# A change to a kernel

A Trainium2 kernel in raw Bass. Each change is traced through the code before it is run; then its result is given, and at the end why.

## The inputs

From the reference program:

~~~python
kernel_name = 'mk_metaformer_d1_conv_nchw128_r2_5d9802'
~~~

The reference program's inputs, by name, type and shape:

~~~text
x: float32 [4, 64, 32, 32]
L0_conv_wq: float32 [64, 64]
L0_conv_wk: float32 [64, 64]
L0_conv_wv: float32 [64, 64]
L0_conv_rel_x: float32 [4, 7]
L0_conv_rel_y: float32 [4, 7]
L0_ffn_ffn_w1: float32 [33, 19, 64, 256]
L0_ffn_ffn_b1: float32 [33, 19, 256]
L0_ffn_ffn_w2: float32 [33, 19, 256, 64]
L0_ffn_ffn_b2: float32 [33, 19, 64]
L0_ffn_wq: float32 [33, 19, 64, 64]
L0_ffn_wk: float32 [33, 19, 64, 64]
L0_ffn_wv: float32 [33, 19, 64, 64]
L0_ffn_wo: float32 [33, 19, 64, 64]
L0_ffn_attn_mask: bool [33, 19]
L0_ffn_ffn_mask: bool [33, 19]
~~~

## The kernel

This version passes the check below. Parts that the changes do not touch are left out, as marked.

~~~python
from contextlib import ExitStack
import concourse.bass as bass
from concourse import mybir
F32 = mybir.dt.float32
F32R = mybir.dt.float32r
I32 = mybir.dt.int32
U32 = mybir.dt.uint32
U8 = mybir.dt.uint8
ALU = mybir.AluOpType
ACT = mybir.ActivationFunctionType
X = mybir.AxisListType.X
P = 128
C = 64
HH, WW = 32, 32
NPOS = HH * WW
COLS = 2 * NPOS
KS, PAD = 7, 3
HP, WP = HH + 2 * PAD, WW + 2 * PAD
BR, BC = 8, 16
KR, KC = BR + KS - 1, BC + KS - 1
NKEY = KR * KC
NCH, CH = 3, 103
NPAIR = 16
XROW, YROW = 64, 96
TX, TY = 32 + KC - 1, 32 + KR - 1
NB, NOPS, HID = 33, 19, 256
NTILE = 16
NT = 2 * NTILE
# ... lines 29 to 37 stand in the diff
        def sb(name, shape, dt=F32):
            return ctx.enter_context(nc.sbuf_tensor(name, shape, dt))
        def sem(name):
            return ctx.enter_context(nc.semaphore(name))
        ps = ctx.enter_context(nc.psum_tensor("ps", [P, 8, 512], F32))
        eye = sb("eye", [P, P])
# ... lines 44 to 55 left out
        osum = tabs[:, 0:COLS]
# ... lines 57 to 60 left out
        xc = sb("xc", [P, COLS])
        sq = sb("sq", [P, COLS])
        h2 = sb("h2", [P, COLS])
        arena = sb("arena", [P, 2 * 2 * NKC * 512])
# ... lines 65 to 68 left out
        prt = arena.rearrange("p (a b c q) -> p a b c q", a=2, b=2, c=NKC)
# ... lines 70 to 81 left out
        ahead_i = sb("ahead_i", [NOPS, NB + 1], I32)
        table = sb("table", [1, NOPS * (NB + 1)], I32)
# ... lines 84 to 89 stand in the diff
        g_st = sb("g_st", [P, 2, 2, NPOS], F32R)
        h_f, g_f = h_st.bitcast(F32), g_st.bitcast(F32)
# ... lines 92 to 119 stand in the diff
                eng.alloc_register(f"{name}_{k}")
                for k in "op entry step cur last stride am fm n_att n_ffn event".split())
            for reg in (n_att, n_ffn, event, cur):
                eng.reg_mov(reg, 0)
            def sections():
                return eng.snap(n_att, min_val=0, max_val=NB) + eng.snap(n_ffn, min_val=0, max_val=NB)
            def load_next():
                eng.wait_ge(S["table_loaded"], 16)
                eng.wait_ge(S["decided"], sections() + 1)
                eng.sem_inc(S["passed"], 1)
                eng.load(op, idx8[0:1, 0:1])
                at = (eng.snap(op, min_val=0, max_val=NOPS - 1) * (NB + 1)
                      + eng.snap(cur, min_val=0, max_val=NB))
                eng.load(entry, table[0:1, bass.ds(at, 1)])
                eng.sem_inc(S["info_read"], 1)
# ... lines 135 to 152 left out
            def run(attention, feed_forward):
                eng.reg_mov(last, step)
                with eng.Fori(step, NB, stride):
                    run_event(attention, feed_forward)
                    eng.reg_alu(stride, step, last, op=ALU.subtract)
                    eng.reg_mov(last, step)
# ... lines 159 to 181 left out
            def attention(a, f, ev, row):
                sp.wait_ge(S["fold_d"], a + 1)
                sp.dma_start(wa[:], attn_pack[bass.ds(row, 1)].rearrange("o c k d -> (o c) k d")
                             ).then_inc(S["aw_loaded"], 16)
            def feed_forward(a, f, ev, row):
                sp.wait_ge(S["ffn_done"], f + 1)
                for h in range(2):
                    sp.dma_start(w1d[C * h:C * h + C, :],
                                 ffn_w1[bass.ds(row, 1)].rearrange("o c k -> (o c) k")
                                 ).then_inc(S["fw_loaded"], 16)
                sp.dma_start(w2p[:], ffn_pack[bass.ds(row, 1)].rearrange("o p k -> (o p) k")
                             ).then_inc(S["fw_loaded"], 16)
# ... lines 194 to 199 left out
                sp.sem_inc(S["passed"], 1)
# ... lines 201 to 205 left out
        def _(pool):
# ... lines 207 to 216 left out
            def stage(b2, hb, xb, p, early=False):
# ... lines 218 to 224 left out
                for h in range(2):
                    src = q_aug[:, bass.ds(2 * h + b2, 1), bass.ds(BR * hb, BR), BC * xb:BC * xb + BC]
                    ins = nc.gpsimd.tensor_tensor(
                        q_st[:, xb, h, :].rearrange("p (a r c) -> p a r c", a=1, c=BC), src,
                        ones_c[:].unsqueeze(2).unsqueeze(3).broadcast_to([P, 1, BR, BC]), ALU.mult)
                ins.then_inc(S["q_staged"], 1)
                if not early:
                    pool.wait_ge(S["v_turned"], p - 1)
                src = v_pad[:, bass.ds(b2, 1), bass.ds(BR * hb, KR), BC * xb:BC * xb + KC]
# ... lines 234 to 243 left out
            with pool.Fori(2, 8) as r:
                b2 = pool.snap(r // 4)
                hb = pool.snap(r % 4)
                for xb in range(2):
                    stage(b2, hb, xb, 2 * r + xb)
            def add_up(j):
# ... lines 250 to 271 stand in the diff
                nc.tensor.matmul(ps[:, j, :], centre_w[:], x2f[:, j * 512:j * 512 + 512],
                                 start=True, stop=True).then_inc(S["centred"], 1)
# ... lines 274 to 280 stand in the diff
                mm.then_inc(S["var_ready"], 1)
            def spread(k, j):
                pe.wait_ge(S["inv_ready"], 4 * k + j + 1)
                for odd in range(2):
                    for r in range(2):
                        mm = nc.tensor.matmul(ps[:, 4 + 2 * (j % 2) + r, P * odd:P * odd + P],
                                              spread_w[C * r:C * r + C, odd, :],
                                              sq[C * r:C * r + C, j * 512:j * 512 + P], start=True, stop=True)
                mm.then_inc(S["spread_ready"], 1)
# ... lines 290 to 293 left out
            for h in range(2):
                mm = nc.tensor.matmul(ps[C * h:C * h + C, 7, 0:TX + TY], wq_nat[:], rel_tab[:],
                                      start=True, stop=True)
            mm.then_inc(S["tab_ready"], 1)
# ... lines 298 to 415 left out
            def turn_row(bank, src=h2):
                nc.tensor.transpose(ps[0:1, bank, 0:P], src[:, 0:1], eye[:]).then_inc(S["row_turned"], 1)
# ... lines 418 to 423 left out
            pe.wait_ge(S["decided"], 1)
# ... lines 425 to 434 left out
            load_next, run, sections = routing(pe)
            load_next()
            variance(1, 3)
# ... lines 438 to 462 stand in the diff
                    mm.then_inc(S["vo_ready"], 1)
                def tile_scores(n):
# ... lines 465 to 472 stand in the diff
                        for part in range(2):
                            mm = nc.tensor.matmul(ps[:, 2 * h + c, :], g_st[:, b2, h, q0:q0 + P],
                                                  h_st[:, b2, h, part, c * 512:c * 512 + 512],
                                                  start=(part == 0), stop=(part == 1))
                    mm.then_inc(S["s_ready"], 1)
                def tile_turn(n):
                    pe.wait_ge(S["s_prob"], base + n + 1)
                    if n == 0:
                        pe.wait_ge(S["vo_copied"], 3 * a + 1)
                    else:
                        pe.wait_ge(S["s_pt"], base + n)
                    for c in range(NKC):
# ... lines 485 to 581 stand in the diff
        @block.scalar
        def _(act):
            def load_table(func):
                nc.scalar.activation(spare[:, 0:1], eps_c[:, 0:1], func)
            def square(k, j):
                act.wait_ge(S["centred"], 4 * k + j + 1)
                nc.scalar.activation(sq[:, j * 512:j * 512 + 512], ps[:, j, :],
                                     ACT.Square).then_inc(S["squared"], 1)
                nc.scalar.copy(xc[:, j * 512:j * 512 + 512], ps[:, j, :]).then_inc(S["centre_copied"], 1)
            def root(k, j):
                act.wait_ge(S["var_ready"], 4 * k + j + 1)
                nc.scalar.activation(sq[:, j * 512:j * 512 + P], ps[:, 4 + 2 * (j % 2), 0:P], ACT.Sqrt,
                                     bias=eps_c[:, k:k + 1]).then_inc(S["std_ready"], 1)
            act.dma_start(wq_nat[:], w_q).then_inc(S["t_loaded"], 16)
            act.dma_start(rel_tab[:], bias_tables).then_inc(S["t_loaded"], 16)
            act.dma_start(eye[:], ident).then_inc(S["eye_loaded"], 16)
# ... lines 598 to 647 left out
            def copy_turned(pp, p, early=False):
# ... lines 649 to 651 left out
                for h in range(2):
                    ins = nc.scalar.copy(prob_t[0:CH, pp, h, :, :],
                                         ps[0:CH, 4 + h, 0:NCH * P].rearrange("p (c q) -> p c q", c=NCH))
                ins.then_inc(S["pt_copied"], 1)
# ... lines 656 to 671 left out
            root(1, 1)
            square(1, 3)
# ... lines 674 to 699 stand in the diff
                                   ps[C * h:C * h + C, GBANK[2 * b2 + c], :]
                                   ).then_inc(S["g_high"], 1)
                def copy_values(i, b2, c0, bank, banks):
                    act.wait_ge(S["vo_ready"], 3 * a + i + 1)
                    nc.scalar.copy(vk[:, b2, c0:c0 + 4 * banks, :],
                                   ps[:, bank:bank + banks, :].rearrange("p b (c d) -> p (b c) d", c=4)
                                   ).then_inc(S["vo_copied"], 1)
                def exps(n):
                    act.wait_ge(S["s_negmax"], base + n + 1)
                    if n >= 2:
                        act.wait_ge(S["s_turned"], base + n - 1)
                    nc.scalar.activation(pr[:, n % 2, :], ps[:, 2 * (n % 2):2 * (n % 2) + 2, :],
# ... lines 712 to 742 stand in the diff
                    act.wait_ge(S["s_turned"], base + n + 1)
                    if n % 8 == 0 and n >= 16:
                        act.wait_ge(S["s_pv"], 4 * a + n // 8 - 1)
                    q0 = (n // 2 % 4) * P
                    nc.scalar.copy(prt[:, n // 8 % 2, n % 2, :, q0:q0 + P],
                                   ps[:, 4:6, :].rearrange("p b (c q) -> p (b c) q", c=4)
                                   ).then_inc(S["s_pt"], 1)
# ... lines 750 to 783 stand in the diff
            nc.vector.memset(idle_in[:], 0.0).then_inc(S["idle_set"], 1)
            nc.vector.memset(eps_c[:, 0:1], LN_C_EPS)
            nc.vector.memset(eps_c[:, 1:2], LN_T_EPS).then_inc(S["eps_set"], 1)
            dve.sem_inc(S["fold_d"], 1)
            dve.sem_inc(S["ffn_done"], 1)
            dve.wait_ge(S["mean_loaded"], 16)
            dve.wait_ge(S["eye_loaded"], 16)
            nc.vector.tensor_tensor(centre_w[:], eye[:], mean_w[:, 0:P], ALU.subtract).then_inc(S["centre_ready"], 1)
            def make_table():
                steps = [0]
                def step(ins):
                    steps[0] += 1
                    ins.then_inc(S["dve_step"], 1)
# ... lines 797 to 806 left out
                by, at = 1, 0
                while by < NB:
                    step(nc.vector.tensor_tensor(ahead[:, 1 - at, 0:NB], ahead[:, at, 0:NB],
                                                 ahead[:, at, by:by + NB], ALU.min))
                    by, at = 2 * by, 1 - at
                nc.vector.tensor_copy(ahead_i[:], ahead[:, at, 0:NB + 1]).then_inc(S["table_ready"], 1)
            def inverse(k, j):
# ... lines 814 to 826 stand in the diff
            scale(0, 1)
            inverse(0, 2)
            inverse(0, 3)
# ... lines 830 to 835 stand in the diff
                for h in range(2):
                    at = C * by_row + 32 * h
                    if not by_row:
                        dst = q_aug[XROW:XROW + 32, 2 * h:2 * h + 2, :, 8 * k:8 * k + 8].rearrange(
                            "p a r w -> p w a r")
                    else:
                        dst = q_aug[YROW:YROW + 32, 2 * h:2 * h + 2, 8 * k:8 * k + 8, :].rearrange(
                            "p a r w -> p r a w")
                    nc.vector.tensor_tensor(
                        dst, ps[at:at + 32, BBANK[k], :].rearrange("p (w a r) -> p w a r", w=8, a=2),
                        masks_xy[at:at + 32, 8 * k:8 * k + 8].unsqueeze(2).unsqueeze(3)
                        .broadcast_to([32, 8, 2, HH]), ALU.add).then_inc(S["bias_added"], 1)
            for k, by_row in ((0, 0), (0, 1), (1, 0), (2, 0), (3, 0)):
                add_bias(k, by_row)
            def maxima(pp, p):
                dve.wait_ge(S["scores_ready"], p + 1)
                nc.vector.tensor_reduce(negmax[:, pp, :], ps[:, 2 * pp:2 * pp + 2, 0:NKEY], X, ALU.max,
                                        negate=True).then_inc(S["negmax_ready"], 1)
            def normalise(pp, p):
                dve.wait_ge(S["exp_done"], p + 1)
                nc.vector.reciprocal(rinv[:, pp, :], rowsum[:, pp, :]).then_inc(S["rinv_ready"], 1)
                dve.wait_ge(S["rinv_ready"], p + 1)
                for h in range(2):
                    ins = nc.vector.tensor_scalar(prob[:, pp, h, 0:NKEY], prob[:, pp, h, 0:NKEY],
                                                  rinv[:, pp, h:h + 1], None, ALU.mult)
                ins.then_inc(S["probs_ready"], 1)
            def copy_values(pp, p, early=False):
                dve.wait_ge(S["v_turned"], p + 1)
                if not early:
                    dve.wait_ge(S["pv_done"], p - 1)
                nc.vector.tensor_copy(v_key[0:CH, pp, :, :],
                                      ps[0:CH, 6, 0:NCH * P].rearrange("p (c d) -> p c d", c=NCH)
                                      ).then_inc(S["vk_copied"], 1)
# ... lines 869 to 889 left out
            with dve.Fori(1, 7) as r:
                b2 = dve.snap(r // 4)
                hb = dve.snap(r % 4)
                for xb in range(2):
# ... lines 894 to 896 left out
                    copy_values(1 - xb, p + 1)
                    add_mixed(b2, hb, xb, p)
            def decide(n, bank, ev=None):
                dve.wait_ge(S["row_turned"], n + 1)
                if ev is not None:
                    dve.wait_ge(S["info_read"], readers * ev + readers)
                dve.sem_inc(S["passed"], 1)
                nc.vector.max(top8[:], ps[0:1, bank, 0:NOPS]).then_inc(S["op_max"], 1)
# ... lines 905 to 922 stand in the diff
            decide(0, 1)
# ... lines 924 to 946 stand in the diff
                    nc.vector.tensor_tensor(g_st[C * (1 - h):C * (1 - h) + C, b2, h, s],
                                            ps[C * h:C * h + C, GBANK[2 * b2 + c], :],
                                            g_f[C * h:C * h + C, b2, h, s], ALU.subtract
                                            ).then_inc(S["g_low"], 1)
                def maxima(n):
                    dve.wait_ge(S["s_ready"], base + n + 1)
                    nc.vector.tensor_reduce(negmax[:, 0, n % 2:n % 2 + 1],
                                            ps[:, 2 * (n % 2):2 * (n % 2) + 2, :],
                                            mybir.AxisListType.XY, ALU.max, negate=True
                                            ).then_inc(S["s_negmax"], 1)
                def normalise(n):
                    dve.wait_ge(S["s_exp"], base + n + 1)
                    nc.vector.reciprocal(rinv[:, 0, n % 2:n % 2 + 1], rowsum[:, 0, n % 2:n % 2 + 1]
                                         ).then_inc(S["s_rinv"], 1)
                    dve.wait_ge(S["s_rinv"], base + n + 1)
# ... lines 962 to 1041 stand in the diff
    key_onehot = np.zeros((C, HP, WP), np.float32)
    for r in range(KC):
# ... lines 1044 to 1057 left out
    for h in range(2):
        rows = slice(C * h, C * h + C)
        mean_mat[rows, rows] = 1.0 / C
        for slot in range(2):
            at = P + 32 * slot + 16 * slot + 8 * h
# ... lines 1063 to 1080 left out
        table, rel, period, length, at = ((0, rel_x, KC, TX, 0) if d < half else (1, rel_y, KR, TY, TX))
# ... lines 1082 to 1091 left out
    b2 = np.concatenate([flat(L0_ffn_ffn_b2)] * 2, axis=1)[:, :, None]
# ... lines 1093 to 1115 left out
~~~

## The check

Each version is built for the chip and then run in the instruction-level simulator with its race detector on. The run must end, and the outputs must be finite and agree with the reference within bounds. A version can fail by a data race, a semaphore race, a deadlock, NaN or inf, wrong values, a read of memory that it has not written, or a refusal by the build. The simulator fills memory that was never written with NaN and refuses most reads of bytes that still belong to an earlier tile.

## Change 1, to the kernel above

~~~diff
--- before.py
+++ after.py
@@ -29,9 +29,10 @@
 NKC = NPOS // P
 SCALE = float(C) ** -0.5
 LN_C_EPS, LN_T_EPS = 1e-6, 1e-5
-GBANK = (2, 6, 7, 6)
+GBANK = (2, 6, 6, 6)
 BBANK = (4, 5, 6, 7)
 W2COLS = 2 * C + 2 + 1
+TWICE = ((0, 0), (1, 0), (0, 1), (1, 1))
 def build(nc, x, w_qk, w_q, w_v, bias_tables, key_onehot, masks, ident, mean_mat, spread_mat, iotas,
           attn_mask, ffn_mask, attn_pack, ffn_w1, ffn_pack, out):
     with ExitStack() as ctx:
@@ -84,6 +85,7 @@
         top8 = sb("top8", [1, 8])
         idx8 = sb("idx8", [1, 8], U32)
         wa = sb("wa", [C, 4, C])
+        twice_w = sb("twice_w", [P, P])
         qk_bd = sb("qk_bd", [P, P])
         vo_bd = sb("vo_bd", [P, P])
         h_st = sb("h_st", [P, 2, 2, 2, NPOS], F32R)
@@ -92,28 +94,25 @@
         vk = sb("vk", [P, 2, NKC, P])
         pr = sb("pr", [P, 2, NPOS])
         w1d = sb("w1d", [P, HID])
-        w1_hi = sb("w1_hi", [P, HID], F32R)
-        w1_st = sb("w1_st", [P, HID], F32R)
         w2p = sb("w2p", [P, W2COLS])
-        hid = xc.rearrange("p (a b) -> p a b", a=4)
-        hid2 = sq.rearrange("p (a b) -> p a b", a=4)
+        hid = [arena[:, t * COLS:t * COLS + COLS].rearrange("p (a b) -> p a b", a=4) for t in range(2)]
         next_steps = nc.dram_tensor("next_steps", (NOPS, NB + 1), I32, kind="Internal").ap()
         names = """x0_loaded x1_loaded eye_loaded w_loaded c_loaded m_loaded t_loaded tabs_zeroed mean_loaded s_loaded zeroed w_zeroed eps_set
             idle_set centre_ready centred centre_copied squared var_ready std_ready normed tab_ready tab_copied qk_ready q_copied
             k_copied v_ready v_copied bias_ready bias_added q_staged v_staged scores_ready
             negmax_ready exp_done rinv_ready probs_ready probs_turned pt_copied v_turned
             vk_copied pv_done mixed spread_ready row_turned dve_step op_max decided passed
-            info_read section_done ffn_done table_ready table_spilled table_loaded
+            info_read ffn_done table_ready table_spilled table_loaded
             inv_ready aw_loaded fw_loaded fold_ready fold_a fold_d g_ready g_high g_low
             vo_ready vo_copied s_ready s_negmax s_exp s_rinv s_prob s_turned s_pt s_pv
-            a_stored w1_act w1_dve high_low_act high_low_dve hid_ready relu_act relu_dve
-            hid_down z_ready summed stored""".split()
+            h_ready twice_set twice_ready twice_high twice_low key_high key_twin key_low key_low_twin
+            hid_ready relu_act relu_dve hid_down summed stored""".split()
         S = {n: sem(n) for n in names}
         x_parts = [[x[2 * h + b2] for h in range(2)] for b2 in range(2)]
         o_parts = [[out[2 * h + b2].rearrange("c r w -> c (r w)") for h in range(2)] for b2 in range(2)]
         x2f = x2.rearrange("p a h w -> p (a h w)")
         block = ctx.enter_context(nc.Block())
-        readers = 5
+        readers = 4
         def routing(eng):
             name = eng.engine.name
             op, entry, step, cur, last, stride, am, fm, n_att, n_ffn, event = (
@@ -250,22 +249,9 @@
                 s = slice(j * 512, j * 512 + 512)
                 nc.gpsimd.tensor_tensor(osum[:, s], x2f[:, s], h2[:, s], ALU.add
                                         ).then_inc(S["summed"], 1)
-            load_next, run, sections = routing(pool)
-            load_next()
+            pool.wait_ge(S["h_ready"], 4)
             for j in range(4):
-                pool.wait_ge(S["normed"], 4 + j + 1)
                 add_up(j)
-            def attention(a, f, ev, row):
-                for j in range(4):
-                    pool.wait_ge(S["a_stored"], 4 * a + j + 1)
-                    pool.sem_inc(S["passed"], 1)
-                    add_up(j)
-            def feed_forward(a, f, ev, row):
-                for j in range(4):
-                    pool.wait_ge(S["z_ready"], 4 * f + j + 1)
-                    pool.sem_inc(S["passed"], 1)
-                    add_up(j)
-            run(attention, feed_forward)
         @block.tensor
         def _(pe):
             def centre(j):
@@ -274,7 +260,7 @@
             def variance(k, j):
                 pe.wait_ge(S["squared"], 4 * k + j + 1)
                 if j >= 2:
-                    pe.wait_ge(S["normed"], 4 * k + j - 1)
+                    pe.wait_ge(S["h_ready" if k else "normed"], j - 1)
                 for s in range(4):
                     mm = nc.tensor.matmul(ps[32 * s:32 * s + 32, 4 + 2 * (j % 2), 0:P], mean_w[:, P:P + 32],
                                           sq[:, j * 512 + P * s:j * 512 + P * s + P], start=True, stop=True)
@@ -438,25 +424,31 @@
             spread(1, 2)
             spread(1, 3)
             def attention(a, f, ev, row):
-                pe.wait_ge(S["normed"], 8)
+                base = pe.snap(NT * a)
+                chunks = pe.snap(4 * pe.snap(a + f))
                 pe.wait_ge(S["aw_loaded"], 16 * (a + 1))
+                pe.wait_ge(S["h_ready"], chunks + 3)
                 pe.sem_inc(S["passed"], 1)
                 for h in range(2):
-                    nc.tensor.matmul(ps[C * h:C * h + C, 0, 0:C], wa[:, 0, :], wa[:, 1, :],
+                    nc.tensor.matmul(ps[C * h:C * h + C, 2, 0:C], wa[:, 0, :], wa[:, 1, :],
                                      start=True, stop=True)
-                    mm = nc.tensor.matmul(ps[C * h:C * h + C, 1, 0:C], wa[:, 2, :], wa[:, 3, :],
+                    mm = nc.tensor.matmul(ps[C * h:C * h + C, 3, 0:C], wa[:, 2, :], wa[:, 3, :],
                                           start=True, stop=True)
                 mm.then_inc(S["fold_ready"], 1)
-                base = pe.snap(NT * a)
-                parts = pe.snap(16 * pe.snap(a + f))
+                def twice(c, bank):
+                    for h in range(2):
+                        mm = nc.tensor.matmul(ps[:, bank + h, :], twice_w[C * h:C * h + C, :],
+                                              h2[C * h:C * h + C, c * 512:c * 512 + 512],
+                                              start=True, stop=True)
+                    mm.then_inc(S["twice_ready"], 1)
                 def queries(b2, c):
-                    if (b2, c) == (1, 1):
-                        pe.wait_ge(S["g_low"], 8 * a + 4)
+                    if b2 == 1:
+                        pe.wait_ge(S["g_low"], 8 * a + 4 + 2 * c)
                     s0 = b2 * NPOS + c * 512
                     nc.tensor.matmul(ps[:, GBANK[2 * b2 + c], :], qk_bd[:], h2[:, s0:s0 + 512],
                                      start=True, stop=True).then_inc(S["g_ready"], 1)
-                def values(b2, chunks, bank):
-                    for i, c in enumerate(chunks):
+                def values(b2, cs, bank):
+                    for i, c in enumerate(cs):
                         s0 = b2 * NPOS + c * P
                         mm = nc.tensor.matmul(ps[:, bank + i // 4, (i % 4) * P:(i % 4) * P + P],
                                               h2[:, s0:s0 + P], vo_bd[:], start=True, stop=True)
@@ -465,8 +457,13 @@
                     b2, q0, h = n // NTILE, (n % NTILE) // 2 * P, n % 2
                     if n % 8 < 2:
                         pe.wait_ge(S["g_low"], 8 * a + 2 * (n // 8) + h + 1)
-                    if n % NTILE < 2:
-                        pe.wait_ge(S["high_low_act"], parts + 4 * (2 * b2 + 1) + 3 + h)
+                    if n < 2:
+                        pe.wait_ge(S["twice_low"], 4 * a + 3 + h)
+                    elif n % NTILE < 2:
+                        pe.wait_ge(S["key_high"], 4 * a + 3 + h)
+                        pe.wait_ge(S["key_twin"], 4 * a + 3 + h)
+                        pe.wait_ge(S["key_low"], 4 * a + 3 + h)
+                        pe.wait_ge(S["key_low_twin"], 4 * a + 3 + h)
                     if n >= 2:
                         pe.wait_ge(S["s_exp"], base + n - 1)
                     for c in range(2):
@@ -485,97 +482,93 @@
                         mm = nc.tensor.transpose(ps[:, 4 + c // 4, (c % 4) * P:(c % 4) * P + P],
                                                  pr[:, n % 2, c * P:c * P + P], eye[:])
                     mm.then_inc(S["s_turned"], 1)
-                def mix_chunk(k, c):
-                    g, cols = k // 2, slice(k % 2 * 256, k % 2 * 256 + 256)
-                    if c == 0:
-                        pe.wait_ge(S["s_pt"], base + 4 * k + 4)
-                        if k == 0:
-                            pe.wait_ge(S["g_low"], 8 * a + 6)
-                        if k == 2:
-                            pe.wait_ge(S["vo_copied"], 3 * a + 3)
-                        if k == 4:
-                            pe.wait_ge(S["decided"], a + f + 2)
-                        if k >= 4 and k % 2 == 0:
-                            pe.wait_ge(S["a_stored"], 4 * a + g - 1)
-                    for h in range(2):
-                        mm = nc.tensor.matmul(ps[C * h:C * h + C, 7 - g % 2, cols],
-                                              vk[:, k // 4, c, C * h:C * h + C],
-                                              prt[:, g % 2, h, c, cols],
-                                              start=(c == 0), stop=(c == NKC - 1))
-                    if k % 2 == 1 and c == NKC - 1:
+                def mix(j):
+                    g, cols = j // 4, slice(j % 4 * P, j % 4 * P + P)
+                    pe.wait_ge(S["s_pt"], base + 2 * j + 2)
+                    if j == 8:
+                        pe.wait_ge(S["vo_copied"], 3 * a + 3)
+                    if j % 4 == 0 and j > 0:
+                        pe.wait_ge(S["h_ready"], chunks + 4 + g)
+                    for c in range(NKC):
+                        for h in range(2):
+                            mm = nc.tensor.matmul(ps[C * h:C * h + C, 7, cols],
+                                                  vk[:, g // 2, c, C * h:C * h + C],
+                                                  prt[:, g % 2, h, c, cols],
+                                                  start=(c == 0), stop=(c == NKC - 1))
+                    if j % 4 == 3:
                         mm.then_inc(S["s_pv"], 1)
+                pe.wait_ge(S["h_ready"], chunks + 4)
+                twice(0, 4)
                 pe.wait_ge(S["fold_a"], a + 1)
-                pe.wait_ge(S["high_low_dve"], parts + 8)
                 queries(0, 0)
-                pe.wait_ge(S["fold_d"], a + 2)
-                pe.wait_ge(S["section_done"], a + f + 1)
-                values(0, range(NKC), 4)
+                twice(1, 6)
                 tile_scores(0)
                 tile_scores(1)
+                pe.wait_ge(S["fold_d"], a + 2)
+                values(0, range(NKC), 4)
                 for n in range(NT):
                     if n + 2 < NT:
                         tile_scores(n + 2)
-                    if n >= 4 and n % 4 > 0:
-                        mix_chunk(n // 4 - 1, n % 4 * 2)
+                    if n == NT - 1:
+                        mix(14)
                     tile_turn(n)
-                    if n == 0:
+                    if 3 <= n < NT - 1 and n % 2 == 1:
+                        mix((n - 3) // 2)
+                    if n == 1:
                         queries(0, 1)
-                    if n == 1:
+                    if n == 4:
                         queries(1, 0)
-                    if n == 3:
+                    if n == 6:
                         queries(1, 1)
-                    if n == 6:
+                    if n == 8:
                         pe.wait_ge(S["g_low"], 8 * a + 8)
                         values(1, range(4), 6)
-                    if n == 8:
+                    if n == 10:
                         pe.wait_ge(S["vo_copied"], 3 * a + 2)
                         values(1, range(4, NKC), 6)
-                    if n >= 4 and n % 4 == 0:
-                        mix_chunk(n // 4 - 1, 0)
-                    if n >= 4:
-                        mix_chunk(n // 4 - 1, n % 4 * 2 + 1)
                     if n == 14:
-                        pe.wait_ge(S["a_stored"], 4 * a + 1)
-                        turn_row(7)
-                for c in range(NKC):
-                    mix_chunk(NT // 4 - 1, c)
+                        pe.wait_ge(S["vo_copied"], 3 * a + 3)
+                        pe.wait_ge(S["h_ready"], chunks + 5)
+                        turn_row(6)
+                mix(15)
             def feed_forward(a, f, ev, row):
-                pe.wait_ge(S["normed"], 8)
-                pe.wait_ge(S["w1_act"], f + 1)
-                pe.wait_ge(S["w1_dve"], 2 * f + 2)
-                parts = pe.snap(16 * pe.snap(a + f))
-                def up(t):
-                    b2, s0 = t // 2, t % 2 * 512
+                chunks = pe.snap(4 * pe.snap(a + f))
+                pe.wait_ge(S["fw_loaded"], 48 * (f + 1))
+                def up(t, c):
+                    set0 = 4 * (t % 2)
+                    pe.wait_ge(S["h_ready"], chunks + t + 1)
                     for h in range(2):
-                        pe.wait_ge(S["high_low_act"], parts + 4 * t + 3 + h)
-                        if t > 0:
-                            pe.wait_ge(S["relu_act"], 8 * f + 2 * t - 1 + h)
-                            pe.wait_ge(S["relu_dve"], 8 * f + 2 * t - 1 + h)
-                        for c in range(2):
-                            for part in range(2):
-                                mm = nc.tensor.matmul(ps[:, 2 * h + c, :], w1_st[:, c * P:c * P + P],
-                                                      h_st[:, b2, h, part, s0:s0 + 512],
-                                                      start=(part == 0), stop=(part == 1))
-                        mm.then_inc(S["hid_ready"], 1)
+                        mm = nc.tensor.matmul(ps[:, set0 + 2 * h + c, :],
+                                              w1d[C * h:C * h + C, c * P:c * P + P],
+                                              h2[C * h:C * h + C, t * 512:t * 512 + 512],
+                                              start=True, stop=True)
+                    mm.then_inc(S["hid_ready"], 1)
                 def down(t):
-                    pe.wait_ge(S["relu_act"], 8 * f + 2 * t + 2)
-                    pe.wait_ge(S["relu_dve"], 8 * f + 2 * t + 2)
-                    src = hid if t % 2 == 0 else hid2
-                    for c in range(2):
+                    set0, first = 4 * (t % 2), t // 2
+                    for i in range(2):
+                        c = i ^ first
+                        pe.wait_ge(S["relu_act"], 8 * f + 2 * t + i + 1)
+                        pe.wait_ge(S["relu_dve"], 8 * f + 2 * t + i + 1)
                         for h in range(2):
-                            mm = nc.tensor.matmul(ps[C * h:C * h + C, 4 + t % 3, :],
-                                                  w2p[:, c * C:c * C + C], src[:, 2 * h + c, :],
-                                                  start=(c == 0), stop=(c == 1))
+                            mm = nc.tensor.matmul(ps[C * h:C * h + C, set0 + first, :],
+                                                  w2p[:, c * C:c * C + C], hid[t % 2][:, 2 * h + c, :],
+                                                  start=(i == 0), stop=(i == 1))
                     mm.then_inc(S["hid_down"], 1)
-                up(0)
-                up(1)
-                pe.wait_ge(S["section_done"], a + f + 1)
+                up(0, 0)
+                up(0, 1)
+                pe.wait_ge(S["h_ready"], chunks + 4)
+                up(1, 0)
+                up(1, 1)
                 down(0)
-                up(2)
+                up(2, 1)
+                pe.wait_ge(S["h_ready"], chunks + 5)
+                up(2, 0)
                 down(1)
-                pe.wait_ge(S["z_ready"], 4 * f + 1)
-                turn_row(7)
-                up(3)
+                turn_row(6)
+                up(3, 1)
+                pe.wait_ge(S["h_ready"], chunks + 6)
+                pe.wait_ge(S["decided"], a + f + 2)
+                up(3, 0)
                 down(2)
                 down(3)
             run(attention, feed_forward)
@@ -674,26 +667,14 @@
             root(1, 2)
             root(1, 3)
             load_table(ACT.Exp)
-            def high(t, h):
-                rows = slice(C * h, C * h + C)
-                nc.scalar.copy(h_st[rows, t // 2, h, 0, t % 2 * 512:t % 2 * 512 + 512],
-                               h2[rows, t * 512:t * 512 + 512]).then_inc(S["high_low_act"], 1)
-            def low(parts, t, h):
-                act.wait_ge(S["high_low_dve"], parts + 4 * t + 2 + 2 * h)
-                s = slice(t % 2 * 512, t % 2 * 512 + 512)
-                nc.scalar.copy(h_st[C * (1 - h):C * (1 - h) + C, t // 2, h, 1, s],
-                               h_f[C * h:C * h + C, t // 2, h, 1, s]).then_inc(S["high_low_act"], 1)
             load_next, run, sections = routing(act)
             load_next()
-            for t in range(2):
-                act.wait_ge(S["normed"], 4 + t + 1)
-                high(t, 0)
-                high(t, 1)
-                low(0, t, 0)
-                low(0, t, 1)
             def attention(a, f, ev, row):
                 base = act.snap(NT * a)
-                parts = act.snap(16 * act.snap(a + f))
+                def twice_high(c, h, bank):
+                    act.wait_ge(S["twice_ready"], 2 * a + c + 1)
+                    nc.scalar.copy(h_st[:, 0, h, 0, c * 512:c * 512 + 512], ps[:, bank + h, :]
+                                   ).then_inc(S["twice_high"], 1)
                 def query_high(b2, c, h):
                     act.wait_ge(S["g_ready"], 4 * a + 2 * b2 + c + 1)
                     nc.scalar.copy(g_st[C * h:C * h + C, b2, h, c * 512:c * 512 + 512],
@@ -712,31 +693,38 @@
                                          ACT.Exp, bias=negmax[:, 0, n % 2:n % 2 + 1],
                                          accum_out=rowsum[:, 0, n % 2:n % 2 + 1]
                                          ).then_inc(S["s_exp"], 1)
+                def key_high(c, h):
+                    rows, s0 = slice(C * h, C * h + C), c * 512
+                    nc.scalar.copy(h_st[rows, 1, h, 0, s0:s0 + 512], h2[rows, NPOS + s0:NPOS + s0 + 512]
+                                   ).then_inc(S["key_high"], 1)
+                def key_low_twin(c, h):
+                    s = slice(c * 512, c * 512 + 512)
+                    act.wait_ge(S["key_low"], 4 * a + 2 * c + h + 1)
+                    nc.scalar.copy(h_st[C * (1 - h):C * (1 - h) + C, 1, h, 1, s],
+                                   h_f[C * h:C * h + C, 1, h, 1, s]).then_inc(S["key_low_twin"], 1)
                 act.wait_ge(S["fold_ready"], a + 1)
                 for h in range(2):
                     ins = nc.scalar.mul(qk_bd[C * h:C * h + C, C * h:C * h + C],
-                                        ps[C * h:C * h + C, 0, 0:C], SCALE)
+                                        ps[C * h:C * h + C, 2, 0:C], SCALE)
                 ins.then_inc(S["fold_a"], 1)
+                twice_high(0, 0, 4)
                 query_high(0, 0, 0)
+                twice_high(1, 0, 6)
+                twice_high(0, 1, 4)
                 query_high(0, 0, 1)
+                twice_high(1, 1, 6)
                 exps(0)
                 copy_values(0, 0, 0, 4, 2)
-                def next_high(t, h):
-                    act.wait_ge(S["a_stored"], 4 * a + t + 1)
-                    high(t, h)
-                between = {1: lambda: (query_high(0, 1, 0), query_high(0, 1, 1)),
-                           2: lambda: (query_high(1, 0, 0), query_high(1, 0, 1)),
-                           3: lambda: high(2, 0),
-                           4: lambda: (query_high(1, 1, 0), query_high(1, 1, 1)),
-                           5: lambda: high(2, 1), 7: lambda: copy_values(1, 1, 0, 6, 1),
-                           8: lambda: low(parts, 2, 0),
-                           9: lambda: (copy_values(2, 1, 4, 6, 1), low(parts, 2, 1)),
-                           10: lambda: (high(3, 0), high(3, 1)),
-                           12: lambda: low(parts, 3, 0), 13: lambda: low(parts, 3, 1),
-                           16: lambda: next_high(0, 0), 17: lambda: next_high(0, 1),
-                           18: lambda: low(parts + 16, 0, 0), 19: lambda: low(parts + 16, 0, 1),
-                           23: lambda: next_high(1, 0), 24: lambda: next_high(1, 1),
-                           25: lambda: low(parts + 16, 1, 0), 26: lambda: low(parts + 16, 1, 1)}
+                between = {0: lambda: (key_high(0, 0), key_high(0, 1)),
+                           2: lambda: (query_high(0, 1, 0), query_high(0, 1, 1)),
+                           3: lambda: key_high(1, 0),
+                           4: lambda: (query_high(1, 0, 0), query_high(1, 0, 1)),
+                           6: lambda: (query_high(1, 1, 0), query_high(1, 1, 1)),
+                           7: lambda: key_high(1, 1),
+                           8: lambda: copy_values(1, 1, 0, 6, 1),
+                           10: lambda: (copy_values(2, 1, 4, 6, 1), key_low_twin(0, 0)),
+                           11: lambda: key_low_twin(0, 1),
+                           12: lambda: key_low_twin(1, 0), 13: lambda: key_low_twin(1, 1)}
                 for n in range(NT):
                     if n + 1 < NT:
                         exps(n + 1)
@@ -750,34 +738,26 @@
                     if n in between:
                         between[n]()
             def feed_forward(a, f, ev, row):
-                act.wait_ge(S["normed"], 8)
                 act.wait_ge(S["fw_loaded"], 48 * (f + 1))
-                nc.scalar.copy(w1_st[0:C, :], w1d[0:C, :]).then_inc(S["w1_act"], 1)
-                parts = act.snap(16 * act.snap(a + f))
-                def relu(t, h):
-                    dst = hid if t % 2 == 0 else hid2
-                    act.wait_ge(S["hid_ready"], 8 * f + 2 * t + h + 1)
+                def relu(t, i):
+                    c = i ^ (t // 2)
+                    act.wait_ge(S["hid_ready"], 8 * f + 2 * t + i + 1)
                     if t >= 2:
                         act.wait_ge(S["hid_down"], 4 * f + t - 1)
-                    nc.scalar.activation(dst[:, 2 * h, :], ps[:, 2 * h, :], ACT.Relu,
-                                         bias=w2p[:, 2 * C:2 * C + 1]).then_inc(S["relu_act"], 1)
-                for t in range(2):
+                    nc.scalar.activation(hid[t % 2][:, c, :], ps[:, 4 * (t % 2) + c, :], ACT.Relu,
+                                         bias=w2p[:, 2 * C + c:2 * C + c + 1]).then_inc(S["relu_act"], 1)
+                def store(t):
+                    act.wait_ge(S["hid_down"], 4 * f + t + 1)
+                    act.wait_ge(S["summed"], 4)
+                    nc.scalar.activation(h2[:, t * 512:t * 512 + 512], ps[:, 4 * (t % 2) + t // 2, :],
+                                         ACT.Identity, bias=w2p[:, 2 * C + 2:2 * C + 3]
+                                         ).then_inc(S["h_ready"], 1)
+                for t in range(4):
                     relu(t, 0)
-                    if t == 0:
-                        act.wait_ge(S["section_done"], a + f + 1)
-                    high(t + 2, 0)
-                    high(t + 2, 1)
-                    low(parts, t + 2, 0)
                     relu(t, 1)
-                    low(parts, t + 2, 1)
-                for t in range(2):
-                    relu(t + 2, 0)
-                    relu(t + 2, 1)
-                    act.wait_ge(S["z_ready"], 4 * f + t + 1)
-                    high(t, 0)
-                    high(t, 1)
-                    low(parts + 16, t, 0)
-                    low(parts + 16, t, 1)
+                    if t > 0:
+                        store(t - 1)
+                store(3)
             run(attention, feed_forward)
         @block.vector
         def _(dve):
@@ -814,13 +794,13 @@
                 rstd = sq[:, j * 512:j * 512 + P]
                 dve.wait_ge(S["std_ready"], 4 * k + j + 1)
                 nc.vector.reciprocal(rstd, rstd).then_inc(S["inv_ready"], 1)
-            def scale(k, j):
+            def scale(k, j, done="normed"):
                 at, bank = j * 512, 4 + 2 * (j % 2)
                 dve.wait_ge(S["centre_copied"], 4 * k + j + 1)
                 dve.wait_ge(S["spread_ready"], 4 * k + j + 1)
                 nc.vector.tensor_tensor(h2[:, at:at + 512].rearrange("p (b q) -> p b q", b=2),
                                         xc[:, at:at + 512].rearrange("p (b q) -> p b q", b=2),
-                                        ps[:, bank:bank + 2, 0:256], ALU.mult).then_inc(S["normed"], 1)
+                                        ps[:, bank:bank + 2, 0:256], ALU.mult).then_inc(S[done], 1)
             inverse(0, 0)
             inverse(0, 1)
             scale(0, 0)
@@ -830,6 +810,11 @@
             scale(0, 2)
             scale(0, 3)
             make_table()
+            for h in range(2):
+                for at in range(2):
+                    ins = nc.vector.tensor_copy(twice_w[C * h:C * h + C, C * at:C * at + C],
+                                                eye[C * h:C * h + C, C * h:C * h + C])
+            ins.then_inc(S["twice_set"], 1)
             dve.wait_ge(S["c_loaded"], 16 * 5)
             def add_bias(k, by_row):
                 dve.wait_ge(S["bias_ready"], k + 1)
@@ -905,18 +890,6 @@
                 dve.wait_ge(S["op_max"], n + 1)
                 dve.sem_inc(S["passed"], 1)
                 nc.vector.max_index(idx8[:], top8[:], ps[0:1, bank, 0:NOPS]).then_inc(S["decided"], 1)
-            def high_low(parts, t, h):
-                rows = slice(C * h, C * h + C)
-                s, cols = slice(t % 2 * 512, t % 2 * 512 + 512), slice(t * 512, t * 512 + 512)
-                nc.vector.tensor_copy(h_st[C * (1 - h):C * (1 - h) + C, t // 2, h, 0, s],
-                                      h2[rows, cols]).then_inc(S["high_low_dve"], 1)
-                dve.wait_ge(S["high_low_act"], parts + 4 * t + 1 + h)
-                nc.vector.tensor_tensor(h_st[rows, t // 2, h, 1, s], h2[rows, cols],
-                                        h_f[rows, t // 2, h, 0, s], ALU.subtract
-                                        ).then_inc(S["high_low_dve"], 1)
-            def first_parts(j):
-                dve.wait_ge(S["normed"], 5)
-                high_low(0, 0, j)
             normalise(1, 15)
             copy_values(1, 15)
             add_mixed(1, 3, 0, 14)
@@ -924,23 +897,22 @@
             add_mixed(1, 3, 1, 15)
             inverse(1, 0)
             inverse(1, 1)
-            scale(1, 0)
-            scale(1, 1)
+            scale(1, 0, "h_ready")
+            scale(1, 1, "h_ready")
             inverse(1, 2)
+            inverse(1, 3)
+            scale(1, 2, "h_ready")
+            scale(1, 3, "h_ready")
             load_next, run, sections = routing(dve)
             load_next()
-            first_parts(0)
-            inverse(1, 3)
-            scale(1, 2)
-            scale(1, 3)
-            first_parts(1)
-            dve.wait_ge(S["normed"], 8)
-            dve.sem_inc(S["section_done"], 1)
-            high_low(0, 1, 0)
-            high_low(0, 1, 1)
             def attention(a, f, ev, row):
                 base = dve.snap(NT * a)
-                parts = dve.snap(16 * dve.snap(a + f))
+                chunks = dve.snap(4 * dve.snap(a + f))
+                def twice_low(c, h, bank):
+                    s = slice(c * 512, c * 512 + 512)
+                    dve.wait_ge(S["twice_high"], 4 * a + TWICE.index((c, h)) + 1)
+                    nc.vector.tensor_tensor(h_st[:, 0, h, 1, s], ps[:, bank + h, :], h_f[:, 0, h, 0, s],
+                                            ALU.subtract).then_inc(S["twice_low"], 1)
                 def query_low(b2, c, h):
                     dve.wait_ge(S["g_high"], 8 * a + 4 * b2 + 2 * c + h + 1)
                     s = slice(c * 512, c * 512 + 512)
@@ -962,80 +934,81 @@
                     nc.vector.tensor_scalar(pr[:, n % 2, :], pr[:, n % 2, :],
                                             rinv[:, 0, n % 2:n % 2 + 1], None, ALU.mult
                                             ).then_inc(S["s_prob"], 1)
+                def split_key(c, h):
+                    rows, s0 = slice(C * h, C * h + C), c * 512
+                    s, cols = slice(s0, s0 + 512), slice(NPOS + s0, NPOS + s0 + 512)
+                    nc.vector.tensor_copy(h_st[C * (1 - h):C * (1 - h) + C, 1, h, 0, s], h2[rows, cols]
+                                          ).then_inc(S["key_twin"], 1)
+                    dve.wait_ge(S["key_high"], 4 * a + 2 * c + h + 1)
+                    nc.vector.tensor_tensor(h_st[rows, 1, h, 1, s], h2[rows, cols],
+                                            h_f[rows, 1, h, 0, s], ALU.subtract).then_inc(S["key_low"], 1)
                 def store(g):
+                    s = slice(g * 512, g * 512 + 512)
                     dve.wait_ge(S["s_pv"], 4 * a + g + 1)
-                    dve.wait_ge(S["summed"], 4 * dve.snap(a + f) + g + 1)
-                    nc.vector.tensor_copy(h2[:, g * 512:g * 512 + 512], ps[:, 7 - g % 2, :]
-                                          ).then_inc(S["a_stored"], 1)
+                    dve.wait_ge(S["summed"], 4)
+                    nc.vector.tensor_copy(h2[:, s], ps[:, 7, :]).then_inc(S["h_ready"], 1)
+                    dve.wait_ge(S["h_ready"], chunks + 5 + g)
+                    nc.vector.tensor_tensor(osum[:, s], h2[:, s], x2f[:, s], ALU.add).then_inc(S["summed"], 1)
                 dve.wait_ge(S["fold_ready"], a + 1)
                 for h in range(2):
                     ins = nc.vector.tensor_copy(vo_bd[C * h:C * h + C, C * h:C * h + C],
-                                                ps[C * h:C * h + C, 1, 0:C])
+                                                ps[C * h:C * h + C, 3, 0:C])
                 ins.then_inc(S["fold_d"], 1)
+                twice_low(0, 0, 4)
                 query_low(0, 0, 0)
+                twice_low(1, 0, 6)
+                twice_low(0, 1, 4)
                 query_low(0, 0, 1)
+                twice_low(1, 1, 6)
                 maxima(0)
                 maxima(1)
-                def next_high_low(t, h):
-                    dve.wait_ge(S["a_stored"], 4 * a + t + 1)
-                    high_low(parts + 16, t, h)
-                between = {2: lambda: (query_low(0, 1, 0), query_low(0, 1, 1)),
-                           3: lambda: (query_low(1, 0, 0), query_low(1, 0, 1)),
-                           5: lambda: (query_low(1, 1, 0), query_low(1, 1, 1)),
-                           7: lambda: high_low(parts, 2, 0), 8: lambda: high_low(parts, 2, 1),
-                           11: lambda: high_low(parts, 3, 0), 12: lambda: high_low(parts, 3, 1),
-                           13: lambda: store(0), 15: lambda: decide(a + f + 1, 7, ev),
-                           17: lambda: next_high_low(0, 0), 18: lambda: next_high_low(0, 1),
-                           21: lambda: store(1),
-                           24: lambda: next_high_low(1, 0), 25: lambda: next_high_low(1, 1),
-                           29: lambda: store(2)}
-                for n in range(NT):
+                between = {2: lambda: split_key(0, 0),
+                           4: lambda: (query_low(0, 1, 0), query_low(0, 1, 1)),
+                           5: lambda: (query_low(1, 0, 0), query_low(1, 0, 1)),
+                           6: lambda: split_key(0, 1),
+                           7: lambda: (query_low(1, 1, 0), query_low(1, 1, 1)),
+                           10: lambda: (split_key(1, 0), split_key(1, 1)),
+                           11: lambda: store(0), 15: lambda: decide(a + f + 1, 6, ev),
+                           19: lambda: store(1), 26: lambda: store(2)}
+                normalise(0)
+                for n in range(1, NT, 2):
                     normalise(n)
+                    if n + 1 < NT:
+                        maxima(n + 1)
+                    if n in between:
+                        between[n]()
                     if n + 2 < NT:
                         maxima(n + 2)
-                    if n in between:
-                        between[n]()
+                    if n + 1 < NT:
+                        normalise(n + 1)
+                    if n + 1 in between:
+                        between[n + 1]()
                 store(3)
-                dve.wait_ge(S["a_stored"], 4 * a + 4)
-                dve.sem_inc(S["section_done"], 1)
             def feed_forward(a, f, ev, row):
+                chunks = dve.snap(4 * dve.snap(a + f))
                 dve.wait_ge(S["fw_loaded"], 48 * (f + 1))
-                nc.vector.tensor_copy(w1_hi[C:P, :], w1d[C:P, :]).then_inc(S["w1_dve"], 1)
-                dve.wait_ge(S["w1_dve"], 2 * f + 1)
-                nc.vector.tensor_tensor(w1_st[C:P, :], w1d[C:P, :], w1_hi[C:P, :].bitcast(F32),
-                                        ALU.subtract).then_inc(S["w1_dve"], 1)
-                parts = dve.snap(16 * dve.snap(a + f))
-                def relu(t, h):
-                    dst = hid if t % 2 == 0 else hid2
-                    dve.wait_ge(S["hid_ready"], 8 * f + 2 * t + h + 1)
-                    nc.vector.tensor_scalar(dst[:, 2 * h + 1, :], ps[:, 2 * h + 1, :],
-                                            w2p[:, 2 * C + 1:2 * C + 2], 0.0, ALU.add, ALU.max
+                def relu(t, i):
+                    c = i ^ (t // 2)
+                    dve.wait_ge(S["hid_ready"], 8 * f + 2 * t + i + 1)
+                    if t >= 2:
+                        dve.wait_ge(S["hid_down"], 4 * f + t - 1)
+                    nc.vector.tensor_scalar(hid[t % 2][:, 2 + c, :], ps[:, 4 * (t % 2) + 2 + c, :],
+                                            w2p[:, 2 * C + c:2 * C + c + 1], 0.0, ALU.add, ALU.max
                                             ).then_inc(S["relu_dve"], 1)
-                def store(t):
-                    dve.wait_ge(S["hid_down"], 4 * f + t + 1)
-                    dve.wait_ge(S["summed"], 4 * dve.snap(a + f) + t + 1)
-                    nc.vector.tensor_scalar(h2[:, t * 512:t * 512 + 512], ps[:, 4 + t % 3, :],
-                                            w2p[:, 2 * C + 2:2 * C + 3], None, ALU.add
-                                            ).then_inc(S["z_ready"], 1)
+                def add_up(t):
+                    s = slice(t * 512, t * 512 + 512)
+                    dve.wait_ge(S["h_ready"], chunks + 5 + t)
+                    nc.vector.tensor_tensor(osum[:, s], h2[:, s], x2f[:, s], ALU.add).then_inc(S["summed"], 1)
                 for t in range(4):
                     relu(t, 0)
-                    if t < 2:
-                        high_low(parts, t + 2, 0)
                     relu(t, 1)
-                    if t < 2:
-                        high_low(parts, t + 2, 1)
                     if t == 2:
-                        decide(a + f + 1, 7, ev)
+                        decide(a + f + 1, 6, ev)
                     if t > 0:
-                        store(t - 1)
-                    if t >= 2:
-                        dve.wait_ge(S["z_ready"], 4 * f + t - 1)
-                        high_low(parts + 16, t - 2, 0)
-                        high_low(parts + 16, t - 2, 1)
-                store(3)
-                dve.wait_ge(S["z_ready"], 4 * f + 4)
+                        add_up(t - 1)
+                dve.wait_ge(S["hid_down"], 4 * f + 4)
                 dve.sem_inc(S["ffn_done"], 1)
-                dve.sem_inc(S["section_done"], 1)
+                add_up(3)
             run(attention, feed_forward)
 def constants():
     import numpy as np
~~~

### Trace

1. The hunks, in order:
- GBANK becomes (2, 6, 6, 6); TWICE is added.
- twice_w [P, P] is added; w1_hi and w1_st go. hid moves from xc/sq to two 2048-column pieces of arena. Semaphores h_ready, twice_*, key_* arrive; a_stored, z_ready, section_done, high_low_* go. readers 5 -> 4.
- Pool leaves the routing and adds only the first four chunks.
- PE: variance waits on h_ready; attention gets fold banks 2 and 3, `twice` in banks 4 to 7 and `mix` in bank 7; ffn reads w1d in fp32 and alternates bank sets 0-3 and 4-7.
- ACT: twice_high, key_high, key_low_twin; the ffn result is stored to h2 by ACT.
- DVE: twice_w set, twice_low, split_key, store plus add into osum; ffn_done moves ahead of add_up(3).

2. Who writes twice_w before the PE reads it? Four DVE copies cover the 2x2 blocks of 64x64. twice_set is incremented, but no printed line waits on it. PE waits `h_ready >= chunks + 4`; those increments sit on later DVE scales. The Trainium skill's PSUM page states that the VectorE queue is strict FIFO, and engine-attached updates fire on completion. Written in full and ordered.

3. Can banks 2 and 3 be folded into at h_ready 3 in the first section? Bank 3 held centre(1,3), read by ACT in square(1,3). scale(1,2) needs spread, inverse and root(1,2), which ACT issues after square(1,3). Closed. After an ffn, h_ready chunks+3 means store(2) has read bank 1, and the relus have left 2 and 3.

4. twice: with a=0, chunk 0 fills banks 4 and 5, chunk 1 banks 6 and 7. ACT high order is (0,0), (1,0), (0,1), (1,1), equal to TWICE. tile_scores(0) waits twice_low 3 (h=0 needs 2); tile 1 waits 4. values(0) into banks 4 and 5 follow tile 1, so every twice read is finished. Bank 3, read for vo_bd, precedes those DVE lows on its queue.

5. Loop for a=0, first trips. n=0: scores(2) wants s_exp 1. n=1: scores(3), turn(1), queries(0,1) to bank 6. n=3: mix(0) wants s_pt 2. n=4: queries(1,0) wants g_low 4, given by DVE between[4], which needs only exps(4) and scores(5), already issued. n=6: queries(1,1) wants g_low 6, from between[5]. n=8: values(1) wants g_low 8, from between[7]. No cycle.

6. Middle: mix(3) at n=9 gives s_pv 1; store(0) in between[11] gives h_ready 5; mix(4) at n=11 waits for 5. maxima(12) ahead of that store needs scores(12), issued at n=10. scores(16) at n=14 wants the third of each key semaphore; key_low_twin(1,0) is ACT between[12]. turn_row(6) at n=14 follows vo_copied 3. Last: mix(7) at 17, store(1) at 19, mix(8) at 19; mix(11) at 25, store(2) at 26, mix(12) at 27; mix(14) before turn(31), then mix(15). Slot 0 of prt is rewritten at n=16 after s_pv 1. Closed.

7. Softmax buffers with the paired DVE order: maxima(n+2) follows normalise(n), so exps(n) has read negmax and the reciprocal has read rowsum before the slots are reused. Closed.

8. ffn banks. t=0: up c=0 writes 0 and 2, c=1 writes 1 and 3. down(0) writes bank 0 after ACT relu i=0. up(2,1) writes 1 and 3 after down(0) waited for all relus; up(2,0) waits store(0). t=2 uses c = 1 first and down(2) writes bank 1. turn_row(6) follows down(1), whose waits cover DVE's read of bank 6; `decided` precedes up(3,0). up(3,0) waits h_ready 6, the reader of bank 4. Closed.

9. Semaphores with two incrementers. h_ready: DVE in attention, ACT in ffn. An ACT store follows down(0), after PE waited chunks+4; a DVE store follows add_up(3) or its own increments. summed: Pool gives 4, and every DVE add follows a wait for 4, its own or ACT's through h_ready. The final SP wait is left out.

10. hid in arena covers columns 0 to 4095, prt slot 0 half 0. Its last mix reader precedes up on PE, and hid_ready releases the relus. Exchange the other way: prt writes follow PE after down(3). Closed.

11. Who still reads w2p when SP reloads it? SP: `sp.wait_ge(S["ffn_done"], f + 1)`, then a DMA to w2p. DVE now does `wait_ge(S["hid_down"], 4 * f + 4)`, `sem_inc(S["ffn_done"], 1)`, then add_up(3). ACT's store(3) reads `bias=w2p[:, 2 * C + 2:...]` after that same hid_down 4. With f=0: hid_down 4 releases both; ffn_done becomes 2; SP for f=1 may write w2p while ACT reads column 130. add_up(2) covers only store(2), h_ready chunks+7. Before, DVE did store(3) itself and waited z_ready 4 before ffn_done.

12. Does something else order SP? `decided` for the next section was given at t=2, earlier. If attention comes between in an event without feed-forward, the next decision needs h_ready of that section, and store(3) is covered. So the hazard arises with two feed-forward sections in a row; the routing masks and inputs are left out. PE is safe there: fw_loaded follows ffn_done, after store(2) read bank 1, and up(1) waits chunks+4.

13. SBUF shrinks by 1.5 KiB per partition. Operands are legal: PSUM with SBUF inputs at equal partitions, matmul outputs of one bank.

14. Ranking: the attention schedule, banks and counts close. The one open access is the reload of w2p against ACT's bias read in store(3), unordered whenever feed-forward follows feed-forward. It is data-dependent, but with up to 33 steps such a pair is plausible, so the forecast leans narrowly to a data race.

Verdict before the run: it fails with a data race (chance of passing: 47 in 100).

### Result

The version failed with a data race.

~~~text
RaceCondition: Single-core race (core 0)
WRITE(w2p) without proper synchronization with prior op READ(w2p) which is Activation instruction #135, but this WRITE is only synchronized with Activation instructions through #134. The current op is SDMA packets on HWDGE queue of SP (qSPDynamicHW) engines 0,1,2,3,4,5,6,7,8,9,10,11,12,13,14,15 (#24 on engine 0).
Prior Instruction I-2510 : ACT Activation wait:S[summed]>=4 out=[dt.float32@h2_set+1536:[[2048, 128], [1, 512]]] in=[dt.float32@ps_set+2560:[[4096, 128], [1, 512]], dt.float32@w2p_set+130:[[131, 128], [1, 1]], 1, 0] func=ActivationFunctionType.Identity  update:S[h_ready]++1
Current Instruction I-174 :  SP DMACopy out=[dt.float32@w2p_set:[[131, 128], [1, 131]], R64[SP_bcreg0_lo:SP_bcreg0_hi]] in=[dt.float32@in_ffn_pack_set:R[SP_tmp_172][[131, 128], [1, 131]], R64[SP_bcreg0_lo:SP_bcreg0_hi]] queue=qSPDynamicHW mode=Copy oob_is_err=True cce_op=AluOpType.bypass single_packet=False ant_dge_precooked=True  update:S[fw_loaded]+=16
~~~

## Trying a fix

Step 11 found it: ACT I-2510 is `store(3)` (`h2_set+1536`, bank 5 at `ps_set+2560`, `w2p_set+130`), and SP's I-174 reloads w2p. `ffn_done` has to follow the store's own increment, `h_ready` chunks + 8, which already implies the removed `hid_down` wait.

~~~diff
--- before.py
+++ after.py
@@ -1007,5 +1007,5 @@
                     if t > 0:
                         add_up(t - 1)
-                dve.wait_ge(S["hid_down"], 4 * f + 4)
+                dve.wait_ge(S["h_ready"], chunks + 8)
                 dve.sem_inc(S["ffn_done"], 1)
                 add_up(3)
~~~

A feed-forward section adds four to `h_ready` from chunks + 4, so chunks + 8 is reached only when `store(3)` has read w2p. That store waited for the fourth `hid_down`, which follows every relu and PE read of w1d and w2p. ACT's path to the store needs nothing from DVE after the relus, so no cycle arises. The remaining risk is a second fault in the final SP wait or another left-out line. Chance of passing: 84 in 100.

The patched version passed the check.

The run confirms that the reported race is gone and that nothing else fails the check; the patched version was not run on a chip. The patch cures the fault: `ffn_done` now follows the completion of the bias read. It gives up the overlap of SP's weight reload with ACT's `store(3)`. The rest of the change stays, and the printed lines show no other place to mend.

## Why change 1 failed

A reload of a buffer has to be ordered after the completion of every read of the old contents. The message names the two accesses that lack this order, and the code shows the missing edge. In the old kernel DVE's own `store(3)` read the bias, and `dve.wait_ge(S["z_ready"], 4 * f + 4)` stood before `ffn_done`.

A chip could be harmed too: the Trainium skill's overview page says that engines synchronize only through semaphores, and that unsynced access to the same memory is a real hazard. A late read would take the next section's bias. How often the DMA wins was not run.

The trace in hindsight. The forecast was right, and step 11 decided it.

Step 12 names the hazard for "two feed-forward sections in a row". Whether the inputs produce such a pair rested on routing lines left out; the message shows that the unordered reload is reached.

Step 9 left the final SP wait open, and the pass of the patched version does not contradict it.

Step 13 is right: "SBUF shrinks by 1.5 KiB per partition". `w1_hi` and `w1_st` free 2 x 256 x 4 = 2048 bytes, and `twice_w` takes 128 x 4 = 512, so the saving is 1536 bytes, which is 1.5 KiB.

To carry over. When the last reader of a reloaded buffer moves to another engine, check that the reload is still ordered after that reader's own completion, through the semaphore which frees the buffer or through another wait, and not merely after the event that lets the reader start.
